# Reordering of the shared-expert pipeline (phase B) at the boundary between token pairs on the tensor, scalar and vector engines

A Trainium2 kernel in raw Bass, reviewed for correctness before it was run.

## The reference

~~~python
import numpy as np
import jax
import jax.numpy as jnp
def _softmax(x, axis=-1):
    return jax.nn.softmax(x, axis=axis)
def _gelu(x):
    return jax.nn.gelu(x, approximate=True)
def _silu(x):
    return jax.nn.silu(x)
def _sigmoid(x):
    return jax.nn.sigmoid(x)
def _layernorm(x, axis=-1, eps=1e-05):
    m = jnp.mean(x, axis=axis, keepdims=True)
    v = jnp.var(x, axis=axis, keepdims=True)
    return (x - m) / jnp.sqrt(v + eps)
def _scatter_add(tgt, idx, src, axis=0):
    return tgt.at[idx].add(src)
def _segment_sum(src, seg, n):
    return jax.ops.segment_sum(src, seg, n)
kernel_name = 'mk_decoder_preln_d1_seqx_r8_2e1750'
def setup_inputs(seed: int=0):
    np.random.seed(seed)
    _w = jnp.asarray
    def _rec_inputs():
        import jax
        import jax.numpy as jnp
        _rk = jax.random.key(seed)
        x = 7.22e-05 + 1 * jax.random.normal(jax.random.fold_in(_rk, 1), (16, 128, 256), jnp.float32)
        _lenS = 128 - jax.random.randint(jax.random.fold_in(_rk, 7), (16,), 0, max(1, 128 // 4) + 1, jnp.int32)
        _lenS2 = 128 - jax.random.randint(jax.random.fold_in(_rk, 8), (16,), 0, max(1, 128 // 4) + 1, jnp.int32)
        _ctx_512P = jax.random.normal(jax.random.fold_in(_rk, 11), (16, 16, 64), jnp.float32)
        _ctx_512c = jax.random.dirichlet(jax.random.fold_in(_rk, 511), 0.3 * jnp.ones((16,), jnp.float32), (16, 128))
        _ctx_512t = jnp.einsum('bsk,bkd->bsd', _ctx_512c, _ctx_512P)
        _ctx_512t = _ctx_512t * jax.lax.rsqrt(jnp.mean(jnp.square(_ctx_512t)) + 1e-12) * 0.953939
        ctx_512 = -0.000514642 + 1.00011 * (_ctx_512t + 0.3 * jax.random.normal(jax.random.fold_in(_rk, 611), (16, 128, 64), jnp.float32))
        return (x, ctx_512)
    x, ctx_512 = _rec_inputs()
    def _L0_attn_setup():
        import jax, jax.numpy as jnp
        import numpy as np
        D_IN = 256
        D_OUT = 256
        NUM_HEADS = 16
        NUM_KV_GROUPS = 4
        GROUP_SIZE = NUM_HEADS // NUM_KV_GROUPS
        HEAD_DIM = D_OUT // NUM_HEADS
        key = jax.random.key(seed)
        ks = jax.random.split(key, 6)
        b, n = (2, 256)
        x = jax.random.normal(ks[0], (b, n, D_IN), dtype=jnp.float32)
        Wq = jax.random.normal(ks[1], (D_IN, D_OUT), dtype=jnp.float32) * (1.0 / np.sqrt(D_IN))
        Wk = jax.random.normal(ks[2], (D_IN, NUM_KV_GROUPS * HEAD_DIM), dtype=jnp.float32) * (1.0 / np.sqrt(D_IN))
        Wv = jax.random.normal(ks[3], (D_IN, NUM_KV_GROUPS * HEAD_DIM), dtype=jnp.float32) * (1.0 / np.sqrt(D_IN))
        Wo = jax.random.normal(ks[4], (D_OUT, D_OUT), dtype=jnp.float32) * (1.0 / np.sqrt(D_OUT))
        bo = jax.random.normal(ks[5], (D_OUT,), dtype=jnp.float32) * 0.01
        return {'x': x, 'Wq': Wq, 'Wk': Wk, 'Wv': Wv, 'Wo': Wo, 'bo': bo}
    _L0_attn_all = _L0_attn_setup()
    _L0_attn_in = {k: v for k, v in _L0_attn_all.items() if k in ('Wq', 'Wk', 'Wv', 'Wo', 'bo')}
    del _L0_attn_all
    def _L0_xattn_setup():
        import jax, jax.numpy as jnp
        import numpy as np
        N_HEADS = 16
        N_KV_HEADS = 4
        ROPE_THETA = 10000.0
        EPS = 1e-05
        def _rms_norm(x, w):
            var = jnp.mean(x * x, axis=-1, keepdims=True)
            return x * jax.lax.rsqrt(var + EPS) * w
        def _rope_sin_cos(T, head_dim, dtype):
            inv_freq = 1.0 / ROPE_THETA ** (jnp.arange(0, head_dim, 2, dtype=jnp.float32) / head_dim)
            t = jnp.arange(T, dtype=jnp.float32)
            freqs = jnp.outer(t, inv_freq)
            emb = jnp.concatenate([freqs, freqs], -1)
            return (jnp.sin(emb).astype(dtype)[None, None], jnp.cos(emb).astype(dtype)[None, None])
        def _rotate_half(x):
            h = x.shape[-1] // 2
            x1, x2 = (x[..., :h], x[..., h:])
            return jnp.concatenate([-x2, x1], axis=-1)
        key = jax.random.key(seed)
        ks = jax.random.split(key, 6)
        B, T, C = (2, 256, 256)
        Ckv = C // N_HEADS * N_KV_HEADS
        return {'q': jax.random.normal(ks[0], (B, T, C), jnp.float32), 'k': jax.random.normal(ks[1], (B, T, Ckv), jnp.float32), 'v': jax.random.normal(ks[2], (B, T, Ckv), jnp.float32), 'q_norm_w': jnp.ones((C,), jnp.float32), 'k_norm_w': jnp.ones((Ckv,), jnp.float32), 'w_out': jax.random.normal(ks[3], (C, C), jnp.float32) * C ** (-0.5)}
    _L0_xattn_all = _L0_xattn_setup()
    _L0_xattn_in = {k: v for k, v in _L0_xattn_all.items() if k in ('q_norm_w', 'k_norm_w', 'w_out')}
    del _L0_xattn_all
    def _L0_ffn_setup():
        import jax, jax.numpy as jnp
        import numpy as np
        B, S, H = (4, 256, 256)
        INTER = 512
        E = 8
        TOPK = 2
        SHARED_I = INTER * 2
        def moe_forward(hidden_states, router_w, w1, w2, w_gate, w_up, w_down):
            b, s, h = hidden_states.shape
            x = hidden_states.reshape(-1, h)
            T = x.shape[0]
            logits = x @ router_w
            top_logits, top_indices = jax.lax.top_k(logits, TOPK)
            scores = jax.nn.softmax(top_logits, axis=-1)
            flat_idx = top_indices.reshape(-1)
            sorted_pos = jnp.argsort(flat_idx, stable=True)
            permuted = x[sorted_pos // TOPK]
            expert_ids = flat_idx[sorted_pos]
            out = jnp.zeros((T * TOPK, h), x.dtype)
            for e in range(E):
                mask = (expert_ids == e)[:, None]
                f1 = permuted * mask @ w1[e]
                g, u = jnp.split(f1, 2, axis=-1)
                act = jax.nn.silu(g) * u
                out = out + jnp.where(mask, act @ w2[e], 0.0)
            unperm = jnp.zeros_like(out).at[sorted_pos].set(out)
            combined = (unperm.reshape(T, TOPK, h) * scores[..., None]).sum(axis=1)
            shared = jax.nn.silu(x @ w_gate) * (x @ w_up) @ w_down
            return (combined + shared).reshape(b, s, h)
        key = jax.random.key(seed)
        ks = jax.random.split(key, 7)
        s = 0.02
        return {'hidden_states': jax.random.normal(ks[0], (B, S, H), jnp.float32), 'router_w': jax.random.normal(ks[1], (H, E), jnp.float32) * s, 'w1': jax.random.normal(ks[2], (E, H, 2 * INTER), jnp.float32) * s, 'w2': jax.random.normal(ks[3], (E, INTER, H), jnp.float32) * s, 'w_gate': jax.random.normal(ks[4], (H, SHARED_I), jnp.float32) * s, 'w_up': jax.random.normal(ks[5], (H, SHARED_I), jnp.float32) * s, 'w_down': jax.random.normal(ks[6], (SHARED_I, H), jnp.float32) * s}
    _L0_ffn_all = _L0_ffn_setup()
    _L0_ffn_in = {k: v for k, v in _L0_ffn_all.items() if k in ('router_w', 'w1', 'w2', 'w_gate', 'w_up', 'w_down')}
    del _L0_ffn_all
    return {'x': x, 'ctx_512': ctx_512, 'L0_attn_Wq': _L0_attn_in['Wq'], 'L0_attn_Wk': _L0_attn_in['Wk'], 'L0_attn_Wv': _L0_attn_in['Wv'], 'L0_attn_Wo': _L0_attn_in['Wo'], 'L0_attn_bo': _L0_attn_in['bo'], 'L0_xattn_q_norm_w': _L0_xattn_in['q_norm_w'], 'L0_xattn_k_norm_w': _L0_xattn_in['k_norm_w'], 'L0_xattn_w_out': _L0_xattn_in['w_out'], 'L0_ffn_router_w': _L0_ffn_in['router_w'], 'L0_ffn_w1': _L0_ffn_in['w1'], 'L0_ffn_w2': _L0_ffn_in['w2'], 'L0_ffn_w_gate': _L0_ffn_in['w_gate'], 'L0_ffn_w_up': _L0_ffn_in['w_up'], 'L0_ffn_w_down': _L0_ffn_in['w_down']}
def reference(x, ctx_512, L0_attn_Wq, L0_attn_Wk, L0_attn_Wv, L0_attn_Wo, L0_attn_bo, L0_xattn_q_norm_w, L0_xattn_k_norm_w, L0_xattn_w_out, L0_ffn_router_w, L0_ffn_w1, L0_ffn_w2, L0_ffn_w_gate, L0_ffn_w_up, L0_ffn_w_down):
    import jax
    import jax.numpy as jnp
    def _L0_attn_ref(x, Wq, Wk, Wv, Wo, bo):
        import jax, jax.numpy as jnp
        import numpy as np
        D_IN = 256
        D_OUT = 256
        NUM_HEADS = 16
        NUM_KV_GROUPS = 4
        GROUP_SIZE = NUM_HEADS // NUM_KV_GROUPS
        HEAD_DIM = D_OUT // NUM_HEADS
        b, n, _ = x.shape
        q = (x @ Wq).reshape(b, n, NUM_KV_GROUPS, GROUP_SIZE, HEAD_DIM)
        k = (x @ Wk).reshape(b, n, NUM_KV_GROUPS, HEAD_DIM)
        v = (x @ Wv).reshape(b, n, NUM_KV_GROUPS, HEAD_DIM)
        scale = 1.0 / np.sqrt(HEAD_DIM).astype(np.float32)
        scores = jnp.einsum('bqgsd,bkgd->bgsqk', q, k) * scale
        causal = jnp.arange(n)[:, None] < jnp.arange(n)[None, :]
        scores = jnp.where(causal, -jnp.inf, scores)
        attn = jax.nn.softmax(scores, axis=-1)
        ctx = jnp.einsum('bgsqk,bkgd->bqgsd', attn, v)
        ctx = ctx.reshape(b, n, D_OUT)
        return ctx @ Wo + bo
    def _L0_xattn_ref(q, k, v, q_norm_w, k_norm_w, w_out):
        import jax, jax.numpy as jnp
        import numpy as np
        N_HEADS = 16
        N_KV_HEADS = 4
        ROPE_THETA = 10000.0
        EPS = 1e-05
        def _rms_norm(x, w):
            var = jnp.mean(x * x, axis=-1, keepdims=True)
            return x * jax.lax.rsqrt(var + EPS) * w
        def _rope_sin_cos(T, head_dim, dtype):
            inv_freq = 1.0 / ROPE_THETA ** (jnp.arange(0, head_dim, 2, dtype=jnp.float32) / head_dim)
            t = jnp.arange(T, dtype=jnp.float32)
            freqs = jnp.outer(t, inv_freq)
            emb = jnp.concatenate([freqs, freqs], -1)
            return (jnp.sin(emb).astype(dtype)[None, None], jnp.cos(emb).astype(dtype)[None, None])
        def _rotate_half(x):
            h = x.shape[-1] // 2
            x1, x2 = (x[..., :h], x[..., h:])
            return jnp.concatenate([-x2, x1], axis=-1)
        B, T, C = q.shape
        hd = C // N_HEADS
        g = N_HEADS // N_KV_HEADS
        q = _rms_norm(q, q_norm_w)
        k = _rms_norm(k, k_norm_w)
        q = q.reshape(B, T, N_HEADS, hd).transpose(0, 2, 1, 3)
        k = k.reshape(B, T, N_KV_HEADS, hd).transpose(0, 2, 1, 3)
        v = v.reshape(B, T, N_KV_HEADS, hd).transpose(0, 2, 1, 3)
        sin, cos = _rope_sin_cos(T, hd, q.dtype)
        q = q * cos + _rotate_half(q) * sin
        k = k * cos + _rotate_half(k) * sin
        qg = q.reshape(B, N_KV_HEADS, g, T, hd)
        scale = 1.0 / jnp.sqrt(jnp.asarray(hd, q.dtype))
        scores = jnp.einsum('bgnqd,bgkd->bgnqk', qg, k) * scale
        causal = jnp.tril(jnp.ones((T, T), bool))
        scores = jnp.where(causal, scores, jnp.asarray(-1e+30, scores.dtype))
        attn = jax.nn.softmax(scores, axis=-1)
        out = jnp.einsum('bgnqk,bgkd->bgnqd', attn, v)
        out = out.reshape(B, N_HEADS, T, hd).transpose(0, 2, 1, 3).reshape(B, T, C)
        return out @ w_out.T
    def _L0_ffn_ref(hidden_states, router_w, w1, w2, w_gate, w_up, w_down):
        import jax, jax.numpy as jnp
        import numpy as np
        B, S, H = (4, 256, 256)
        INTER = 512
        E = 8
        TOPK = 2
        SHARED_I = INTER * 2
        def moe_forward(hidden_states, router_w, w1, w2, w_gate, w_up, w_down):
            b, s, h = hidden_states.shape
            x = hidden_states.reshape(-1, h)
            T = x.shape[0]
            logits = x @ router_w
            top_logits, top_indices = jax.lax.top_k(logits, TOPK)
            scores = jax.nn.softmax(top_logits, axis=-1)
            flat_idx = top_indices.reshape(-1)
            sorted_pos = jnp.argsort(flat_idx, stable=True)
            permuted = x[sorted_pos // TOPK]
            expert_ids = flat_idx[sorted_pos]
            out = jnp.zeros((T * TOPK, h), x.dtype)
            for e in range(E):
                mask = (expert_ids == e)[:, None]
                f1 = permuted * mask @ w1[e]
                g, u = jnp.split(f1, 2, axis=-1)
                act = jax.nn.silu(g) * u
                out = out + jnp.where(mask, act @ w2[e], 0.0)
            unperm = jnp.zeros_like(out).at[sorted_pos].set(out)
            combined = (unperm.reshape(T, TOPK, h) * scores[..., None]).sum(axis=1)
            shared = jax.nn.silu(x @ w_gate) * (x @ w_up) @ w_down
            return (combined + shared).reshape(b, s, h)
        return moe_forward(hidden_states, router_w, w1, w2, w_gate, w_up, w_down)
    x = x + _L0_attn_ref(_layernorm(x, axis=-1), L0_attn_Wq, L0_attn_Wk, L0_attn_Wv, L0_attn_Wo, L0_attn_bo)
    x = x + _L0_xattn_ref(_layernorm(x, axis=-1), ctx_512, ctx_512, L0_xattn_q_norm_w, L0_xattn_k_norm_w, L0_xattn_w_out)
    x = x + _L0_ffn_ref(_layernorm(x, axis=-1), L0_ffn_router_w, L0_ffn_w1, L0_ffn_w2, L0_ffn_w_gate, L0_ffn_w_up, L0_ffn_w_down)
    return x
_drawn_inputs = setup_inputs
def setup_inputs(seed=0):
    import zlib
    import numpy as np
    out = dict(_drawn_inputs(seed))
    spreads = {'L0_xattn_q_norm_w': (1.0, 0.2), 'L0_xattn_k_norm_w': (1.0, 0.2)}
    factors = {'L0_attn_bo': 6.242,
     'L0_ffn_router_w': 4.609,
     'L0_ffn_w1': 3.966,
     'L0_ffn_w2': 3.962,
     'L0_ffn_w_gate': 3.129,
     'L0_ffn_w_up': 3.093,
     'L0_ffn_w_down': 3.097}
    for name, (base, spread) in spreads.items():
        noise = np.random.default_rng([zlib.crc32(name.encode()), seed]).standard_normal(out[name].shape)
        drawn = base * np.exp(spread * noise) if base else spread * noise
        out[name] = jnp.asarray(drawn.astype(out[name].dtype))
    for name, factor in factors.items():
        out[name] = (out[name] * factor).astype(out[name].dtype)
    return out
~~~

## The kernel before

This version passed the check below.

Parts that the change does not touch are left out, as marked.

~~~python
from contextlib import ExitStack
import numpy as np
import concourse.bass as bass
from concourse import mybir
ALU = mybir.AluOpType
ACT = mybir.ActivationFunctionType
AX = mybir.AxisListType
F32 = mybir.dt.float32
F32R = mybir.dt.float32r
BF16 = mybir.dt.bfloat16
F16 = mybir.dt.float16
I32 = mybir.dt.int32
P = 128
D = 256
HEADS, GROUPS, HD = 16, 4, 16
KVD = GROUPS * HD
QKV = D + 2 * KVD
EPS = 1e-5
SCALE = 1.0 / HD ** 0.5
MASKED = -1e30
EXPERTS, INTER, TOPK = 8, 512, 2
SHARED = 2 * INTER
KT = D // P
FT = INTER // P
FLIGHT = 4
UNITS = SHARED // P
UNITS_IN_FLIGHT = 4
BESIDE_ROUTING = 2
SLOTS = 6
STACK = SLOTS * HD
BLOCK = 2 + STACK
VCOLS = 1 + 3 * HD
KV = 2 * GROUPS
HALF = HEADS // 2
WEIGHT, ROW_ID, ROW = D, D + 1, D + 2
L_PRIORITY = 0
L_FULL = L_PRIORITY + EXPERTS
def constants(B, TILES):
# ... lines 39 to 48 left out
    row = np.concatenate([
        EXPERTS - np.arange(EXPERTS), 128.0 * np.arange(B), np.arange(TILES),
        np.tile((np.arange(B) > 0) * 1.0, EXPERTS), np.ones(EXPERTS)]).astype(np.float32)
# ... lines 52 to 55 left out
def decoder_layer(nc, a, out):
    x, ctx_512 = a["x"], a["ctx_512"]
    B = x.shape[0]
    PAIRS = B // 2
    CHOICES = B * P * TOPK
    TILES = CHOICES // P + EXPERTS
    assert TILES % FLIGHT == 0 and B % 2 == 0
    NO_ROW = CHOICES
    dispatched = nc.dram_tensor("dispatched", (TILES * P, ROW), F32, kind="Internal").ap()
    combined = nc.dram_tensor("combined", (CHOICES, D), F32, kind="Internal").ap()
    L_IOTA = L_FULL + B
    L_CARRY = L_IOTA + TILES
    L_ONES = L_CARRY + EXPERTS * B
    top = ExitStack()
    def maker(scope):
        def sb(name, shape, dt):
            return scope.enter_context(nc.sbuf_tensor(name, shape, dt))
# ... lines 73 to 152 left out
    top_priority = sb("top_priority", [P, B], F32)
    masked_logits = sb("masked_logits", [P, B, EXPERTS], F32)
    weight = [sb(f"weight{k}", [P, B], F32) for k in range(2)]
    ratio = sb("ratio", [P, B], F32)
    chosen = sb("chosen", [P, B, EXPERTS], BF16)
    ones_bf = sb("ones_bf", [P, P], BF16)
    earlier_bf = sb("earlier_bf", [P, P], BF16)
    counts = sb("counts", [P, 3, EXPERTS, B], F32)
    upto, begun, place = (counts[:, i] for i in range(3))
    n_tiles = sb("n_tiles", [P, EXPERTS], F32)
    end_tile = sb("end_tile", [P, EXPERTS], F32)
    start_row = sb("start_row", [P, EXPERTS], F32)
    where_fp = [sb(f"where_fp{k}", [P, B], F32) for k in range(2)]
    where = [sb(f"where{k}", [P, B], I32) for k in range(2)]
    assert TILES <= 3 * B
    passed = counts[:].rearrange("p i e b -> p (i e b)")[:, 0:TILES * EXPERTS].rearrange("p (t e) -> p t e", e=EXPERTS)
    tile_expert_fp = sb("tile_expert_fp", [P, TILES], F32)
    tile_expert = sb("tile_expert", [P, TILES], I32)
    row_id_sb = sb("row_id_sb", [P, TOPK, B], I32)
    phase_c.close()
    def over(name, shape, dt):
        words = int(np.prod(shape[1:]))
        t = nc.alloc_sbuf_tensor_at(name, shape, dt, offset=over_shared[0])
        over_shared[0] += -(-words * mybir.dt.size(dt) // 32) * 32
        return t
    tile_in = [over(f"tile_in{u}", [P, ROW], F32) for u in range(FLIGHT)]
    tile_out = [over(f"tile_out{u}", [P, D], F32) for u in range(FLIGHT)]
    xT_fp = [over(f"xT_fp{u}", [P, KT, P], F32) for u in range(2)]
    hT_fp = [over(f"hT_fp{u}", [P, FT, P], F32) for u in range(2)]
    QUARTERS, QB = 4, B // 4
    products = w1_sb[:].rearrange("p e k g n -> p (e k g n)")[:, 0:B * TOPK * D].rearrange(
        "p (c b k n) -> p c b k n", c=QUARTERS, b=QB, k=TOPK)
    psum_a = ExitStack()
    ps_scores = psum_a.enter_context(nc.psum_tensor("ps_scores", [P, HALF, P], F32))
    ps_probs = psum_a.enter_context(nc.psum_tensor("ps_probs", [P, HALF, P], F32))
    ps_stack = psum_a.enter_context(nc.psum_tensor("ps_stack", [P, HALF, P], BF16))
    ps_heads = psum_a.enter_context(nc.psum_tensor("ps_heads", [P, 512], F32))
    ps_proj = psum_a.enter_context(nc.psum_tensor("ps_proj", [P, 512], F32))
    ps_actT = psum_a.enter_context(nc.psum_tensor("ps_actT", [P, 4, P], F32))
    psum_a.close()
    psum_c = ExitStack()
    ps_gu = [psum_c.enter_context(nc.psum_tensor(f"ps_gu{u}", [P, 2, INTER], F32)) for u in range(2)]
    ps_hT = psum_c.enter_context(nc.psum_tensor("ps_hT", [P, FT, P], F32))
    ps_y = psum_c.enter_context(nc.psum_tensor("ps_y", [P, 512], F32))
    ps_router = psum_c.enter_context(nc.psum_tensor("ps_router", [P, 512], F32))
    ps_xT = psum_c.enter_context(nc.psum_tensor("ps_xT", [P, 4, P], F32))
    psum_c.close()
    sems = ExitStack()
    def sem(name):
        return sems.enter_context(nc.semaphore(name))
    lane_loaded, squares_loaded, x_loaded, rest_loaded, qkv_loaded, consts_loaded, attn_loaded, ctx_loaded, shared_loaded = map(
        sem, ["lane_loaded", "squares_loaded", "x_loaded", "rest_loaded", "qkv_loaded", "consts_loaded", "attn_loaded", "ctx_loaded", "shared_loaded"])
    empty_made, emptied = sem("empty_made"), sem("emptied")
    filled_act, unread = sem("filled_act"), sem("unread")
    filled, hi_made, lo_made, kv_step, kv_var, kv_pow, kv_src, kv_h, kv_r, kv_m, kv_l = map(sem, [
        "filled", "hi_made", "lo_made", "kv_step", "kv_var", "kv_pow", "kv_src", "kv_h", "kv_r", "kv_m", "kv_l"])
    shared_hi, shared_lo, a_ends, b_ends = map(sem, ["shared_hi", "shared_lo", "a_ends", "b_ends"])
    def each(names, n):
        return [[sem(f"{name}{i}") for i in range(n)] for name in names]
    stats_done, moments_done, var_eps, rstd_done, xn_done = each(
        ["stats_done", "moments_done", "var_eps", "rstd_done", "xn_done"], 2)
    act_turned, act_hi_done, act_lo_done, projected, proj_read = each([
        "act_turned", "act_hi_done", "act_lo_done", "projected", "proj_read"], 3)
    parts_h, parts_m, parts_l, stack_turned, stack_kept = each([
        "parts_h", "parts_m", "parts_l", "stack_turned", "stack_kept"], 2)
    q_rest, rope_step, q_done = map(sem, ["q_rest", "rope_step", "q_done"])
    scored, max_done, shifted, exp_done, probs_turned, prob_hi_done, prob_lo_done = each([
        "scored", "max_done", "shifted", "exp_done", "probs_turned", "prob_hi_done", "prob_lo_done"], 2)
    heads_done, heads_summed, heads_read, mixed_done = each([
        "heads_done", "heads_summed", "heads_read", "mixed_done"], 2)
    n_stats, n_moments, n_var, n_rstd, n_xn, n_kept = map(sem, ["n_stats", "n_moments", "n_var", "n_rstd", "n_xn", "n_kept"])
    n_turned, n_hi, n_lo, n_routed, n_logits = map(sem, ["n_turned", "n_hi", "n_lo", "n_routed", "n_logits"])
    b_xn, b_turned, b_hi, b_lo = map(sem, ["b_xn", "b_turned", "b_hi", "b_lo"])
    b_gu, b_silu, b_gated, b_hhi, b_hlo, b_down, b_added = map(
        sem, ["b_gu", "b_silu", "b_gated", "b_hhi", "b_hlo", "b_down", "b_added"])
    ones_made, r_step, r_exp, r_in, r_ranked, r_ready, r_meta, r_placed = map(
        sem, ["ones_made", "r_step", "r_exp", "r_in", "r_ranked", "r_ready", "r_meta", "r_placed"])
    r_sent, experts_loaded, ids_loaded = map(sem, ["r_sent", "experts_loaded", "ids_loaded"])
    c_loaded = [sem(f"c_loaded{u}") for u in range(FLIGHT)]
    c_stored = [sem(f"c_stored{u}") for u in range(FLIGHT)]
    c_turned, c_kept, c_gu, c_silu, c_gated, c_hturned, c_hkept, c_down, c_scaled = map(sem, [
        "c_turned", "c_kept", "c_gu", "c_silu", "c_gated", "c_hturned", "c_hkept", "c_down", "c_scaled"])
    pairs_loaded = [sem(f"pairs_loaded{c}") for c in range(QUARTERS)]
    pairs_added, result_stored = sem("pairs_added"), sem("result_stored")
    A_OVER = B
    B_OVER = B + 1
    block = nc.Block()
    block.__enter__()
    def wait_alone(engine, semaphore, value):
        engine.wait_ge(semaphore, value)
        engine.sem_inc(unread, 1)
    def over_elements(engine, step, first=0):
        for b in range(first):
            step(b, b % 2, 2)
        with engine.Fori(first // 2, PAIRS - 1) as it:
            for s in range(2):
                step(2 * it + s, s, 2)
        step(B - 2, 0, 1)
        step(B - 1, 1, 0)
    all_stats = silu[0][:, 0:6 * B].rearrange("p (b n) -> p b n", n=6)
    all_moments = silu[0][:, 6 * B:8 * B].rearrange("p (b n) -> p b n", n=2)
    all_rstd = silu[0][:, 8 * B:9 * B]
    def router_tensor(pe):
        def turn(b, s):
            pe.wait_ge(n_xn, b + 1)
            for t in range(KT):
                mm = pe.transpose(ps_xT[:, t], xn[s][:, t * P:(t + 1) * P], identity)
            mm.then_inc(n_turned, 1)
        def step(b, s, following):
            pe.wait_ge(n_lo, b + 1)
            if following:
                turn(b + 1, 1 - s)
            pe.wait_ge(n_logits, b + 1)
            for t in range(KT):
                mm = three_products(pe, ps_gu[s][:, 0, 0:D], actT_hi[s][:, t], actT_lo[s][:, t],
                                    rt_hi[:, t], rt_lo[:, t], t == 0, t == KT - 1)
            mm.then_inc(n_routed, 1)
        pe.wait_ge(proj_read[2], A_OVER)
        turn(0, 0)
        over_elements(pe, step)
    def router_scalar(act):
        S = nc.scalar
        def step(b, s, following):
            act.wait_ge(n_turned, b + 1)
            S.copy(actT_hi[s][:], ps_xT[:, 0:KT]).then_inc(n_hi, 1)
            S.copy(rows[:, bass.ds(b, 1), 0:D], xn[s][:].unsqueeze(1)).then_inc(n_kept, 1)
        act.wait_ge(proj_read[2], A_OVER)
        over_elements(act, step)
    def router_vector(dve):
        V = nc.vector
        def normalise(b, s):
            V.tensor_scalar(xn[s][:].unsqueeze(1), tokens[:, bass.ds(b, 1), :], all_moments[:, bass.ds(b, 1), 0:1],
                            all_rstd[:, bass.ds(b, 1)], ALU.subtract, ALU.mult).then_inc(n_xn, 1)
        def keep_logits(b, s):
            dve.wait_ge(n_routed, b + 1)
            V.tensor_copy(logits[:, bass.ds(b, 1), :], ps_gu[s][:, 0, 0:EXPERTS].unsqueeze(1)).then_inc(n_logits, 1)
        def step(b, s, following):
            dve.wait_ge(n_hi, b + 1)
            V.tensor_tensor(actT_lo[s][:], ps_xT[:, 0:KT], actT_hi[s][:].bitcast(F32), ALU.subtract).then_inc(n_lo, 1)
            if following == 2:
                dve.wait_ge(n_kept, b + 1)
                normalise(b + 2, s)
            if not (isinstance(b, int) and b == 0):
                keep_logits(b - 1, 1 - s)
        dve.nop().then_inc(n_logits, 2)
        dve.wait_ge(proj_read[2], A_OVER)
        for b in range(B):
            V.bn_stats(all_stats[:, b], tokens[:, b]).then_inc(n_stats, 1)
        for b in range(B):
            dve.wait_ge(n_stats, b + 1)
            V.bn_aggr(all_moments[:, b], all_stats[:, b]).then_inc(n_moments, 1)
        dve.wait_ge(n_rstd, 1)
        for b in range(2):
            normalise(b, b)
        over_elements(dve, step, 2)
        keep_logits(B - 1, 1)
    def router_pool(pool):
        G = nc.gpsimd
        pool.wait_ge(n_moments, B)
        G.tensor_scalar(all_rstd, all_moments[:, :, 1], EPS, None, ALU.add).then_inc(n_var, 1)
        pool.wait_ge(n_var, 1)
        G.tensor_tensor(all_rstd, all_rstd, minus_half[:], ALU.pow).then_inc(n_rstd, 1)
    ps_unit = [ps_gu[v // 2][:, v % 2] for v in range(UNITS_IN_FLIGHT)]
    ps_down = [ps_y, ps_hT[:].rearrange("p t n -> p (t n)")]
    def over_pairs(engine, step):
        for p in range(BESIDE_ROUTING):
            step(p, p, True)
        with engine.Fori(BESIDE_ROUTING, PAIRS - 1) as p:
            step(p, None, True)
        step(PAIRS - 1, PAIRS - 1, False)
    def phase_b_tensor(pe):
        def turn(p):
            pe.wait_ge(b_xn, 2 * p + 2)
            for s in range(2):
                for t in range(KT):
                    mm = pe.transpose(ps_xT[:, KT * s + t], xn[s][:, t * P:(t + 1) * P], identity)
            mm.then_inc(b_turned, 1)
        def gate_up(p, j):
            pe.wait_ge(b_lo, p + 1)
            pe.wait_ge(b_gated, UNITS * p + j + 1)
            c, f = divmod(j, FT)
            cols = slice(f * P, (f + 1) * P)
            for g in range(2):
                dst = ps_unit[j % UNITS_IN_FLIGHT][:, g * 2 * P:(g + 1) * 2 * P]
                for t in range(KT):
                    mm = three_products(pe, dst, wgu_hi[:, t, c, g, cols], wgu_lo[:, t, c, g, cols],
                                        pair_hi[:, t], pair_lo[:, t], t == 0, t == KT - 1)
            mm.then_inc(b_gu, 1)
        def down(p, j):
            pe.wait_ge(b_hlo, UNITS * p + j + 1)
            if j == 0:
                pe.wait_ge(b_added, 2 * p + 1)
            c, f = divmod(j, FT)
            v = j % UNITS_IN_FLIGHT
            for s in range(2):
                mm = three_products(pe, ps_down[s][:, 0:D], hidden_hi[:, v, s], hidden_lo[:, v, s],
                                    wd_hi[:, c, f], wd_lo[:, c, f], j == 0, j == UNITS - 1)
            if j == UNITS - 1:
                mm.then_inc(b_down, 1)
        def step(p, known, following):
            for j in range(UNITS):
                if j + 2 < UNITS:
                    gate_up(p, j + 2)
                elif following:
                    gate_up(p + 1, j + 2 - UNITS)
                down(p, j)
                if j == 2 and following:
                    turn(p + 1)
            if known == 0:
                routing_tensor(pe)
        pe.wait_ge(shared_lo, 2 * B)
        turn(0)
        gate_up(0, 0)
        gate_up(0, 1)
        over_pairs(pe, step)
    def phase_b_scalar(act):
        S = nc.scalar
        def take_rows(p):
            for s in range(2):
                S.copy(xn[s][:].unsqueeze(1), rows[:, bass.ds(2 * p + s, 1), 0:D]).then_inc(b_xn, 1)
        def act_hi(p):
            act.wait_ge(b_turned, p + 1)
            S.copy(pair_hi[:].rearrange("p t s n -> p s t n"), ps_xT[:].rearrange("p (s t) n -> p s t n", s=2)).then_inc(b_hi, 1)
        def gate(p, j):
            v = j % UNITS_IN_FLIGHT
            act.wait_ge(b_gu, UNITS * p + j + 1)
            S.activation(silu_all[:, v], ps_unit[v][:, 0:2 * P], ACT.Silu).then_inc(b_silu, 1)
        def keep_hi(p, j):
            v = j % UNITS_IN_FLIGHT
            act.wait_ge(b_gated, UNITS * p + j + UNITS_IN_FLIGHT + 1)
            S.copy(hidden_hi[:, v].rearrange("p s n -> p (s n)"), silu_all[:, v]).then_inc(b_hhi, 1)
        def step(p, known, following):
            for j in range(UNITS):
                gate(p, j)
                if j == UNITS - 1 and following:
                    act_hi(p + 1)
                keep_hi(p, j)
                if j == 0 and following:
                    take_rows(p + 1)
                if known == 1 and j == 0:
                    routing_scalar(act)
        act.wait_ge(n_kept, B)
        take_rows(0)
        act.wait_ge(n_routed, B)
        act_hi(0)
        over_pairs(act, step)
    def phase_b_vector(dve, routing):
        V = nc.vector
        def act_lo(p):
            dve.wait_ge(b_hi, p + 1)
            V.tensor_tensor(pair_lo[:].rearrange("p t s n -> p s t n"), ps_xT[:].rearrange("p (s t) n -> p s t n", s=2),
                            pair_hi[:].bitcast(F32).rearrange("p t s n -> p s t n"), ALU.subtract).then_inc(b_lo, 1)
        def gated(p, j):
            v = j % UNITS_IN_FLIGHT
            dve.wait_ge(b_silu, UNITS * p + j + 1)
            V.tensor_tensor(silu_all[:, v], silu_all[:, v], ps_unit[v][:, 2 * P:4 * P], ALU.mult).then_inc(b_gated, 1)
        def keep_lo(p, j):
            v = j % UNITS_IN_FLIGHT
            dve.wait_ge(b_hhi, UNITS * p + j + 1)
            V.tensor_tensor(hidden_lo[:, v].rearrange("p s n -> p (s n)"), silu_all[:, v],
                            hidden_hi[:, v].bitcast(F32).rearrange("p s n -> p (s n)"), ALU.subtract).then_inc(b_hlo, 1)
        def add(p):
            dve.wait_ge(b_down, p + 1)
            for s in range(2):
                mine = tokens[:, bass.ds(2 * p + s, 1), :]
                V.tensor_tensor(mine, mine, ps_down[s][:, 0:D].unsqueeze(1), ALU.add).then_inc(b_added, 1)
        def step(p, known, following):
            for j in range(UNITS):
                gated(p, j)
                if j == UNITS - 1 and following:
                    act_lo(p + 1)
                keep_lo(p, j)
                if j == 0 and known != 0:
                    add(p - 1)
                if known is not None and following:
                    routing(known, j)
        for credit, n in ((b_gated, UNITS_IN_FLIGHT), (b_added, 1)):
            dve.nop().then_inc(credit, n)
        act_lo(0)
        over_pairs(dve, step)
        add(PAIRS - 1)
    def routing_vector(dve):
        V = nc.vector
        done = 0
        def then(ins):
            nonlocal done
            ins.then_inc(r_step, 1)
            done += 1
            dve.wait_ge(r_step, done)
        def over_experts(v):
            return v.unsqueeze(2).to_broadcast([P, B, EXPERTS])
        priority = lane[:, L_PRIORITY:L_FULL].unsqueeze(1).to_broadcast([P, B, EXPERTS])
        def choose(k, step):
            source = masked_logits if k else logits
            if step == 0 and k == 0:
                dve.wait_ge(n_logits, B + 2)
                dve.wait_ge(lane_loaded, 16)
                V.memset(ones_bf[:], 1.0).then_inc(ones_made, 1)
                then(V.tensor_copy(earlier_bf[:], earlier_fp))
            elif step == 0:
                then(V.scalar_tensor_tensor(masked_logits[:], pick[0][:], -3e38, logits[:], ALU.mult, ALU.add))
            if step == 0:
                then(V.tensor_reduce(best[k][:], source[:], AX.X, ALU.max))
            elif step == 1:
                then(V.tensor_tensor(hit[:], source[:], over_experts(best[k][:]), ALU.is_ge))
                then(V.tensor_tensor(hit[:], hit[:], priority, ALU.mult))
            else:
                then(V.tensor_reduce(top_priority[:], hit[:], AX.X, ALU.max))
                then(V.tensor_tensor(pick[k][:], hit[:], over_experts(top_priority[:]), ALU.is_ge))
            if step == 2 and k == 1:
                then(V.tensor_tensor(ratio[:], best[1][:], best[0][:], ALU.subtract))
                V.tensor_tensor(chosen[:], pick[0][:], pick[1][:], ALU.add).then_inc(r_in, 1)
        ranks = ps_router[:, 0:B * EXPERTS].rearrange("p (b e) -> p e b", e=EXPERTS)
        totals = ps_router[:, B * EXPERTS:2 * B * EXPERTS].rearrange("p (b e) -> p e b", e=EXPERTS)
        flat = lambda v: v.rearrange("p e b -> p (e b)")
        full = lane[:, L_FULL:L_IOTA].unsqueeze(1).to_broadcast([P, EXPERTS, B])
        def weights_and_counts():
            dve.wait_ge(r_exp, 1)
            then(V.tensor_scalar(weight[0][:], ratio[:], 1.0, None, ALU.add))
            then(V.reciprocal(weight[0][:], weight[0][:]))
            then(V.tensor_tensor(weight[1][:], ratio[:], weight[0][:], ALU.mult))
            dve.wait_ge(r_ranked, 1)
            then(V.tensor_copy(place, totals))
            then(V.tensor_tensor_scan(flat(upto), lane[:, L_CARRY:L_ONES], flat(place), 0.0, ALU.mult, ALU.add))
        def tiles_of_experts():
            then(V.tensor_tensor(begun, upto[:, :, B - 1:B].to_broadcast([P, EXPERTS, B]), full, ALU.is_gt))
            then(V.tensor_reduce(n_tiles[:], begun, AX.X, ALU.add))
            then(V.tensor_scalar(n_tiles[:], n_tiles[:], 1.0, None, ALU.max))
            then(V.tensor_tensor_scan(end_tile[:], lane[:, L_ONES:], n_tiles[:], 0.0, ALU.mult, ALU.add))
            then(V.tensor_tensor(start_row[:], end_tile[:], n_tiles[:], ALU.subtract))
            then(V.tensor_scalar(start_row[:], start_row[:], float(P), None, ALU.mult))
        def places():
            then(V.tensor_tensor(place, upto, place, ALU.subtract))
            then(V.tensor_tensor(place, place, ranks, ALU.add))
            then(V.tensor_tensor(place, place, start_row[:].unsqueeze(2).to_broadcast([P, EXPERTS, B]), ALU.add))
        def places_of_choice(k):
            then(V.tensor_tensor(hit[:], pick[k][:], place.rearrange("p e b -> p b e"), ALU.mult))
            then(V.tensor_reduce(where_fp[k][:], hit[:], AX.X, ALU.add))
            V.tensor_copy(where[k][:], where_fp[k][:]).then_inc(r_placed, 1)
        def expert_of_tiles():
            ends = end_tile[:].unsqueeze(1).to_broadcast([P, TILES, EXPERTS])
            tiles = lane[:, L_IOTA:L_CARRY].unsqueeze(2).to_broadcast([P, TILES, EXPERTS])
            then(V.tensor_tensor(passed, ends, tiles, ALU.is_le))
            then(V.tensor_reduce(tile_expert_fp[:], passed, AX.X, ALU.add))
            then(V.tensor_scalar(tile_expert_fp[:], tile_expert_fp[:], float(EXPERTS - 1), None, ALU.min))
            V.tensor_copy(tile_expert[:], tile_expert_fp[:]).then_inc(r_ready, 1)
        def routing(p, j):
            for k in range(TOPK):
                for step in range(3):
                    if (p, j) == (0, 1 + 3 * k + step):
                        choose(k, step)
            if (p, j) == (1, 2):
                weights_and_counts()
            elif (p, j) == (1, 3):
                tiles_of_experts()
            elif (p, j) == (1, 4):
                places()
            elif (p, j) == (1, 5):
                places_of_choice(0)
            elif (p, j) == (1, 6):
                places_of_choice(1)
            elif (p, j) == (1, 7):
                expert_of_tiles()
        return routing
    def routing_tensor(pe):
        pe.wait_ge(r_in, 1)
        m = chosen[:].rearrange("p b e -> p (b e)")
        pe.matmul(ps_router[:, 0:B * EXPERTS], earlier_bf[:], m, start=True, stop=True)
        pe.matmul(ps_router[:, B * EXPERTS:2 * B * EXPERTS], ones_bf[:], m, start=True, stop=True).then_inc(r_ranked, 1)
    def routing_scalar(act):
        act.wait_ge(r_step, 13)
        nc.scalar.activation(ratio[:], ratio[:], ACT.Exp).then_inc(r_exp, 1)
    def routing_pool(pool):
        G = nc.gpsimd
        pool.wait_ge(emptied, 16)
        pool.wait_ge(ids_loaded, 16)
        pool.wait_ge(n_kept, B)
        for k in range(TOPK):
            pool.wait_ge(r_placed, k + 1)
            if k > 0:
                pool.wait_ge(r_sent, 16 * B)
            G.tensor_copy(rows[:, :, WEIGHT], weight[k][:])
            G.tensor_copy(rows[:, :, ROW_ID].bitcast(I32), row_id_sb[:, k]).then_inc(r_meta, 1)
            pool.wait_ge(r_meta, k + 1)
            for b in range(B):
                pool.indirect_dma_start(dispatched, bass.IndirectOffsetOnAxis(ap=where[k][:, b:b + 1], axis=0),
                                        rows[:, b], None, bounds_check=TILES * P - 1, oob_is_err=False).then_inc(r_sent, 16)
    def over_tiles(engine, step, registers=None):
        def experts_from(i):
            return registers(i) if registers else [None] * (FLIGHT + 1)
        with engine.Fori(0, TILES // FLIGHT - 1) as it:
            e = experts_from(FLIGHT * it)
            for u in range(FLIGHT):
                step(FLIGHT * it + u, u, it, e[u:], 2)
        e = experts_from(TILES - FLIGHT)
        for u in range(FLIGHT):
            step(TILES - FLIGHT + u, u, TILES // FLIGHT - 1, e[u:], min(2, FLIGHT - 1 - u))
    def phase_c_sync(sp):
        sp.wait_ge(r_sent, 16 * B * TOPK)
        for u in range(FLIGHT):
            sp.dma_start(tile_in[u][:], dispatched[u * P:(u + 1) * P, :]).then_inc(c_loaded[u], 16)
        with sp.Fori(1, TILES // FLIGHT) as it:
            for u in range(FLIGHT):
                sp.wait_ge(c_stored[u], 16 * it)
                sp.dma_start(tile_in[u][:], dispatched[bass.ds((FLIGHT * it + u) * P, P), :]).then_inc(c_loaded[u], 16)
    def phase_c_tensor(pe):
        def turn(i, u, loads):
            pe.wait_ge(c_loaded[u], 16 * loads)
            pe.wait_ge(c_kept, i + 1)
            for t in range(KT):
                mm = pe.transpose(ps_xT[:, t], tile_in[u][:, t * P:(t + 1) * P], identity)
            mm.then_inc(c_turned, 1)
        def gate_up(i, u, e):
            v = u % 2
            pe.wait_ge(c_kept, i + 2)
            pe.wait_ge(c_gated, i + 1)
            for g in range(2):
                for t in range(KT):
                    mm = pe.matmul(ps_gu[v][:, g], xT_fp[v][:, t], w1_sb[:, bass.ds(e, 1), t, g],
                                   start=t == 0, stop=t == KT - 1)
            mm.then_inc(c_gu, 1)
        def turn_hidden(i, u):
            v = u % 2
            pe.wait_ge(c_gated, i + 3)
            pe.wait_ge(c_hkept, i + 1)
            for t in range(FT):
                mm = pe.transpose(ps_hT[:, t], silu[v][:, t * P:(t + 1) * P], identity)
            mm.then_inc(c_hturned, 1)
        def down(i, u, e):
            v = u % 2
            pe.wait_ge(c_hkept, i + 2)
            pe.wait_ge(c_scaled, i + 1)
            for t in range(FT):
                mm = pe.matmul(ps_y[:, 0:D], hT_fp[v][:, t], w2_sb[:, bass.ds(e, 1), t], start=t == 0, stop=t == FT - 1)
            mm.then_inc(c_down, 1)
        def registers(i):
            n = FLIGHT + 1 if not isinstance(i, int) else FLIGHT
            return [pe.value_load(tile_expert[0:1, bass.ds(i + j, 1)], min_val=0, max_val=EXPERTS - 1) for j in range(n)]
        def step(i, u, r, e, following):
            turn_hidden(i, u)
            if following:
                gate_up(i + 1, u + 1, e[1])
            if following == 2:
                turn(i + 2, (u + 2) % FLIGHT, r + (u + 2) // FLIGHT + 1)
            down(i, u, e[0])
        pe.wait_ge(r_ready, 1)
        pe.wait_ge(experts_loaded, 16 * 2 * EXPERTS)
        first = registers(0)[0]
        turn(0, 0, 1)
        gate_up(0, 0, first)
        turn(1, 1, 1)
        over_tiles(pe, step, registers)
    def phase_c_scalar(act):
        S = nc.scalar
        def step(i, u, r, e, following):
            act.wait_ge(c_gu, i + 1)
            S.activation(silu[u % 2][:], ps_gu[u % 2][:, 0], ACT.Silu).then_inc(c_silu, 1)
        over_tiles(act, step)
    def phase_c_vector(dve):
        V = nc.vector
        for credit, n in ((c_kept, 1), (c_hkept, 1), (c_gated, 2), (c_scaled, 1)):
            dve.nop().then_inc(credit, n)
        def keep_x(i, u):
            dve.wait_ge(c_turned, i + 1)
            V.tensor_copy(xT_fp[u % 2][:], ps_xT[:, 0:KT]).then_inc(c_kept, 1)
        def gated(i, u):
            dve.wait_ge(c_silu, i + 1)
            V.tensor_tensor(silu[u % 2][:], silu[u % 2][:], ps_gu[u % 2][:, 1], ALU.mult).then_inc(c_gated, 1)
        def keep_h(i, u):
            dve.wait_ge(c_hturned, i + 1)
            V.tensor_copy(hT_fp[u % 2][:], ps_hT[:]).then_inc(c_hkept, 1)
        def scale(i, u):
            dve.wait_ge(c_down, i + 1)
            V.tensor_scalar(tile_out[u][:], ps_y[:, 0:D], tile_in[u][:, WEIGHT:WEIGHT + 1], None, ALU.mult).then_inc(c_scaled, 1)
        def step(i, u, r, e, following):
            keep_h(i, u)
            if following == 2:
                keep_x(i + 2, u + 2)
            if following:
                gated(i + 1, u + 1)
            scale(i, u)
        keep_x(0, 0)
        gated(0, 0)
        keep_x(1, 1)
        over_tiles(dve, step)
# ... lines 638 to 674 left out
    STACKS = [(0, 0, 2), (1, -2, 0), (1, -2, 1), (1, -2, 2), (0, 1, 0), (0, 1, 1)]
    PROJECTIONS = [(1, -1), (0, 1), (2, -3)]
# ... lines 677 to 687 left out
    SHARES = [(flat_gu[0], raw_gu, n_gu), (flat_d[0], raw_d, n_d)]
    LOW_SHARES = [(flat_gu[1], flat_gu[0], raw_gu, n_gu), (flat_d[1], flat_d[0], raw_d, n_d)]
# ... lines 690 to 735 left out
    def _(pe):
# ... lines 737 to 746 left out
        def project(k, b, nb):
# ... lines 748 to 757 left out
            else:
# ... lines 759 to 761 left out
                for t in range(KT):
                    mm = three_products(pe, ps_proj[:, 0:D], actT_hi[s][:, t], actT_lo[s][:, t],
                                        wproj_hi[:, k - 1, t], wproj_lo[:, k - 1, t],
                                        k == 2 and t == 0, t == KT - 1)
            mm.then_inc(projected[k], 1)
        def turn_stack(a, offset, g, b, nb):
# ... lines 768 to 776 left out
            for h in range(n):
                if a == 0:
                    src = stack[(nb + offset) % 2][:, first + h, 2:BLOCK]
                elif g == 0:
                    src = cross_kv[:, bass.ds(e, 1), h, 2:BLOCK]
                else:
# ... lines 783 to 868 left out
    def _(dve):
        V = nc.vector
# ... lines 871 to 925 left out
        def setup_beside(nb, slot):
            if (nb, slot) == (-1, 1):
                ctx_squares()
            elif (nb, slot) == (-1, 3):
                rotary_weights()
                low_weights()
            elif (nb, slot) == (0, 0):
                dve.wait_ge(rest_loaded, 16)
                ctx_cosines()
            elif (nb, slot) == (0, 1):
                ctx_sines()
            elif (nb, slot) == (0, 3):
                ctx_rest()
            elif (nb, slot) == (1, 2):
                ctx_last()
        def norm_stats(a, e):
# ... lines 942 to 1036 left out
    def _(act):
        S = nc.scalar
# ... lines 1039 to 1064 left out
        def setup_beside(nb, slot):
            if (nb, slot) == (-1, 2):
                high_weights()
                ctx_values()
            elif (nb, slot) == (0, 2):
                ctx_high()
            elif (nb, slot) == (1, 1):
                ctx_middle()
        def act_hi(k, e):
            act.wait_ge(act_turned[k], e + 1)
            S.copy(actT_hi[k % 2][:], ps_actT[:, 0:KT]).then_inc(act_hi_done[k], 1)
# ... lines 1076 to 1126 left out
        def iteration(b, nb):
            keep_stack(0, 0, 2, b, nb)
            probs_hi(b, nb, -1)
            if exists(nb - 1):
                act_hi(1, b - 1)
            exponentials(b, nb, 0)
            keep_stack(1, -2, 0, b, nb)
# ... lines 1134 to 1139 left out
            if exists(nb + 1):
                act_hi(0, b + 1)
            keep_stack(1, -2, 1, b, nb)
            exponentials(b, nb, 1)
# ... lines 1144 to 1149 left out
            if exists(nb - 3):
                act_hi(2, b - 3)
            if exists(nb + 1):
                middle_parts_self(b + 1, (nb + 1) % 2)
# ... lines 1154 to 1165 left out
    def _(pool):
        G = nc.gpsimd
# ... lines 1168 to 1237 left out
_INS = {"x": "x", "ctx_512": "ctx_512", "wq": "L0_attn_Wq", "wk": "L0_attn_Wk", "wv": "L0_attn_Wv", "wo": "L0_attn_Wo",
# ... lines 1239 to 1241 left out
def kernel(**inputs):
# ... lines 1243 to 1248 left out
    B = arrays["x"].shape[0]
# ... lines 1250 to 1252 left out
    aps = {name: nc.dram_tensor(f"in_{name}", v.shape, mybir.dt.from_np(v.dtype), kind="ExternalInput").ap()
           for name, v in arrays.items()}
    out = nc.dram_tensor("out", arrays["x"].shape, F32, kind="ExternalOutput").ap()
# ... lines 1256 to 1259 left out
~~~

## The change

The change shortens the handover from one token pair to the next in the shared-expert phase. The scalar and vector engines now split the next pair's transposed activations into high and low parts before they handle the last unit of the current pair, so the operands of `gate_up(p + 1, 0)` are ready earlier. The tensor engine runs `down(p, UNITS - 2)` before `gate_up(p + 1, 0)`, and `down(p, UNITS - 1)` before `gate_up(p + 1, 1)`, so it has work while the split is made. An explicit wait on `b_gu` replaces the protection that `gate(p, UNITS - 1)` used to give `pair_hi`.

~~~diff
--- before.py
+++ after.py
@@ -349,16 +349,19 @@
                                     wd_hi[:, c, f], wd_lo[:, c, f], j == 0, j == UNITS - 1)
             if j == UNITS - 1:
                 mm.then_inc(b_down, 1)
         def step(p, known, following):
-            for j in range(UNITS):
-                if j + 2 < UNITS:
-                    gate_up(p, j + 2)
-                elif following:
-                    gate_up(p + 1, j + 2 - UNITS)
+            for j in range(UNITS - 2):
+                gate_up(p, j + 2)
                 down(p, j)
                 if j == 2 and following:
                     turn(p + 1)
+            down(p, UNITS - 2)
+            if following:
+                gate_up(p + 1, 0)
+            down(p, UNITS - 1)
+            if following:
+                gate_up(p + 1, 1)
             if known == 0:
                 routing_tensor(pe)
         pe.wait_ge(shared_lo, 2 * B)
         turn(0)
@@ -382,11 +385,12 @@
             act.wait_ge(b_gated, UNITS * p + j + UNITS_IN_FLIGHT + 1)
             S.copy(hidden_hi[:, v].rearrange("p s n -> p (s n)"), silu_all[:, v]).then_inc(b_hhi, 1)
         def step(p, known, following):
             for j in range(UNITS):
+                if j == UNITS - 1 and following:
+                    act.wait_ge(b_gu, UNITS * p + UNITS)
+                    act_hi(p + 1)
                 gate(p, j)
-                if j == UNITS - 1 and following:
-                    act_hi(p + 1)
                 keep_hi(p, j)
                 if j == 0 and following:
                     take_rows(p + 1)
                 if known == 1 and j == 0:
@@ -417,11 +421,11 @@
                 mine = tokens[:, bass.ds(2 * p + s, 1), :]
                 V.tensor_tensor(mine, mine, ps_down[s][:, 0:D].unsqueeze(1), ALU.add).then_inc(b_added, 1)
         def step(p, known, following):
             for j in range(UNITS):
-                gated(p, j)
                 if j == UNITS - 1 and following:
                     act_lo(p + 1)
+                gated(p, j)
                 keep_lo(p, j)
                 if j == 0 and known != 0:
                     add(p - 1)
                 if known is not None and following:
~~~

## The check

The check is the build for the chip, then a run in the instruction-level simulator with its race detector on. The run must end, and the outputs must be finite and agree with the reference within bounds. The ways it can end:

A. it passes
B. a data race: two accesses to the same memory (SBUF, PSUM or DRAM) that nothing orders, a PSUM bank conflict among them
C. a semaphore race: a wait that different increments can meet, or an increment or clear that is not ordered with a wait and can change what the wait sees
D. deadlock or hang: instructions wait on each other for ever, whether the build finds the cycle, the simulator stops, or the run times out
E. NaN or inf turns up in an output or on the way
F. wrong values: finite, but they differ from the reference by more than the check allows
G. a read of memory that was never written or still holds another tile's data, or an access out of bounds
H. the build refuses the kernel: no space, an operand or instruction that the hardware rules do not allow, or a check of the builder such as low-precision accumulation
I. the chip stops the program with an error

## The review, before the run

With B = 16 there are 8 pairs, 8 units per pair and 4 unit slots. Below, u = 8p + j.

**`pair_hi` overwritten early (the place that deserves the least trust).** `act_hi(p + 1)` now precedes `gate(p, 7)`, whose `b_gu` wait used to protect the buffer. The last reader is `gate_up(p, 7)`, which raises `b_gu` to 8p + 8. The new `act.wait_ge(b_gu, UNITS * p + UNITS)` waits for exactly 8p + 8. `act_lo(p)`, the other reader, precedes every `gate_up(p, ·)` through `b_lo`. Safe.

**`pair_lo` overwritten early.** `act_lo(p + 1)` now precedes `gated(p, 7)`, so the old chain through `b_silu` is gone. The new chain is `gate_up(p, 7)` → `b_gu` → the scalar wait → `act_hi` → `b_hi` = p + 2 → `act_lo`. It covers the last read of `pair_lo`. Safe.

**`ps_xT`.** `turn(p + 1)` stays at j = 2, behind `gate_up(p, 0)`, which waited `b_lo >= p + 1`. `act_hi` waits `b_turned >= p + 2`, and `act_lo` reads only after `b_hi`. Scalar and vector reads of this bank are therefore serial.

**`xn`.** `take_rows(p + 1)` follows `gate(p, 0)`. Its `b_gu` count comes after `turn(p)` in tensor order. Safe.

**Deadlock at the boundary.**
- Tensor order is `gate_up(p,7)`, `down(p,5)`, `down(p,6)`, `gate_up(p+1,0)`, `down(p,7)`, `gate_up(p+1,1)`.
- `gate_up(p,7)` needs `b_gated >= 8p + 8`. With the credit of 4 that means `gated(p,3)`.
- `down(p,6)` needs `keep_lo(p,6)`, which the vector engine issues before `act_lo(p + 1)`.
- `act_hi(p + 1)` needs `gate_up(p,7)` and `turn(p + 1)`, both ahead of `down(p,6)`.
- `gate_up(p+1,0)` needs `b_lo >= p + 2` and `b_gated >= 8p + 9`, which is `gated(p,4)`.
- `down(p,7)` needs `keep_lo(p,7)`. That needs `gated(p,7)`, then `gate(p,7)`, whose `b_gu` is already met.
- No wait points forward, so there is no cycle.

**Slots of `hidden_hi`, `hidden_lo` and `silu_all`.** Rewriting slot u % 4 relies on `down(u - 4)` preceding `gate_up(u)` in tensor order. Unit 8p + 8 now follows `down` of 8p + 6, unit 8p + 9 follows 8p + 7, and unit 8p + 10 follows 8p + 7. Each bound is equal to or stronger than before. The wait on `b_hlo` inside those `down` calls also orders `keep_lo(u - 4)` before `gate(u)`.

**PSUM banks.** `ps_unit` takes four banks; `ps_y`, `ps_hT`, `ps_router` and `ps_xT` take one each, which makes eight. `gate_up(p + 1, 0)` and `(p + 1, 1)` write banks 0 and 1 after `gated(p,4)` and `gated(p,5)`, while `gate(p,7)` reads bank 3. The `ps_down` groups stay open from j = 0 to j = 7 in banks that no `gate_up` touches. The Trainium skill's PSUM page says a starting matmul clears written-bits only in its own bank, so partial sums survive.

**`add`.** `down(p + 1, 0)` still waits `b_added >= 2p + 3`, that is the credit plus both adds of pairs 0 to p. `add(p)` waits `b_down >= p + 1`, raised by `down(p,7)`, ahead of `gate_up(p+1,1)`.

**Counts and edges.** Each pair still has eight `gate_up` and eight `down` calls. Units 0 and 1 of pair 0 come from the prologue. The last step issues `gate_up` 2 to 7 and then `down` 6 and 7 alone. Every semaphore touched keeps a single incrementing engine.

**Routing.** `routing_tensor` now follows `gate_up(1,1)`, which needs only `gated(0,5)`. `r_in` comes from vector slot (0, 6), and `r_step` reaches 13 there. `r_ranked` is first needed at (1, 2).

**Phase C.** It starts from credits that the vector engine issues after `add(PAIRS - 1)`, unchanged.

**Numerics and build.** Products, accumulation order and dtypes are the same. Two waits in a row with loop-dependent values already occur in `gate_up`.

A 93%, B 3%, C 1%, D 2%, E 0%, F 1%, G 0%, H 0%, I 0%.

Forecast: A

## The result

The version passed the check.

## Which parts matter

Each of these was run through the same check:

- the change without its part at lines 361 to 361 (from `if known == 0:`) of the kernel before: deadlocked ("DeadlockException: Deadlock detected! / simulate(): machine quiescent with 40 timeline(s) still parked — deadlock: /   core 0 I-107: parked on SemWait { wait: SyncWait { sync_type: semaphore, id: 209, ant_name: Some("b_added"), wait_mode: sem_ge_imm, wait_value: Some(17), wait_reg: None }, receive_overhead_ns: 0 }")
- the change without its part at lines 386 to 388 (from `gate(p, j)`) of the kernel before: passed the check

## Why

**Splitting the next pair early.** `pair_hi` and `pair_lo` have one buffer each, so pair p + 1 may overwrite them only after `gate_up(p, 7)` has read them.
- In the old order, `gate(p, 7)` stood before `act_hi(p + 1)` and waited for `b_gu` = 8p + 8.
- The new order puts `act.wait_ge(b_gu, UNITS * p + UNITS)` there, which is the same count.
- `act_lo(p + 1)` waits for `b_hi`, so the one wait covers both buffers.

One run restored the scalar engine's old order and kept the other two engines' changes. It passed. The scalar move is therefore not needed for correctness, and the old and new orders guard the buffers equally.

**A slip that would race (not run).** Take the scalar move without the explicit wait. `keep_hi(p, 6)` proves only that `gated(p, 6)` ran, and so that `gate_up(p, 6)` ran. Nothing would order `gate_up(p, 7)` before the overwrite.

**A slip that would hang (not run).** A count one higher would ask for `gate_up(p + 1, 0)`. That call waits for `b_lo` = p + 2 from `act_lo(p + 1)`, which needs `act_hi(p + 1)`, which stands behind the wait.

**Tensor order.** In the new `step`, `gate_up(p, 7)` and `turn(p + 1)` stand before `down(p, 6)`. `gate_up(p + 1, 0)` stands after it.
- `down(p, 6)` needs `keep_lo(p, 6)`, which the vector engine issues before `act_lo(p + 1)`.
- `down(p, 7)` needs `keep_lo(p, 7)`, and through it `gate(p, 7)`, whose `b_gu` count is already met.

Every wait points to work that can already be reached.

**PSUM slots.** `gate_up(p + 1, 0)` waits for `b_gated` = 8p + 9. Less the credit of 4 that is `gated(p, 4)`, the last reader of slot 0. In tensor order `down(p, 6)` now stands before `gate_up(p + 1, 0)` and `down(p, 7)` before `gate_up(p + 1, 1)`, and every other `gate_up` follows the same `down` as before, so slot reuse is no looser than before.

**The run with the inserted tail left out.** The loop then stops at `down(p, 5)`, and `mm.then_inc(b_down, 1)`, guarded by `j == UNITS - 1`, never runs. By the code:
- On the vector engine, `add(0)` stands in step 1 after `keep_lo(1, 0)` and waits for `b_down` = 1.
- On the tensor engine, `down(1, 0)` stands in step 1 after `gate_up(1, 2)` and waits for `b_added` = 3.
- The vector engine waits for an increment that no instruction makes, and the tensor engine waits for the vector engine.

The tool names a wait on `b_added` for 17. With B = 16 this equals `B_OVER`, the credit plus all sixteen adds. Its place in the code is not shown.

**What the evidence does not settle.** That deadlock shows only that the last two `down` calls and the next pair's first two `gate_up` calls cannot all be left out together. It does not test their order. The vector move alone, the explicit wait alone and any gain in time were not run.

## On a chip

The pass shows that the race detector found no unordered pair in the simulated run and that the values agree; it gives no chip timing and does not show whether the reorder shortens the handover. The Trainium skill's page "TensorE: Matmul & The Clock Gate" says idle gaps of more than about 3 µs can lower the array's clock, so any gain may depend in part on gaps that nothing shown measures.

## The review in hindsight

The forecast was right. The deciding step was to ask what `gate(p, UNITS - 1)` had protected before the move and to compare counts: "The new `act.wait_ge(b_gu, UNITS * p + UNITS)` waits for exactly 8p + 8." The run with the scalar engine's old order agrees that both placements are sound.

The second useful step was to write out the tensor order at the boundary and check that `gate_up(p,7)` and `turn(p + 1)` stand ahead of `down(p,6)`. That excluded a cycle through the moved `act_hi`.

One small imprecision: on routing, the review says `gate_up(1,1)` "needs only `gated(0,5)`". It also waits for `b_lo` = 2. `gate_up(1, 0)` stands earlier in tensor order and has already met that count, so the conclusion holds.

## What to carry to other kernels

When an overwrite of a single buffer moves ahead of an instruction whose wait guarded it, find the last reader on each engine, compute its semaphore count, and check that the new place waits for at least that count, directly or through a chain of waits, and for nothing that itself needs the overwrite. Then list each engine's order at the loop boundary and check that every wait is met by work that does not stand behind that same wait. When the last trips of a loop are peeled off, check that increments tied to the last index, such as `b_down` here, are still issued; the run without the tail deadlocked.
